# A change to a kernel

A Trainium2 kernel in Tile for eight cores. Each change is traced through the code before it is run; then its result is given, and at the end why.

## The inputs

From the reference program:

~~~python
kernel_name = 'mk_adj_preln_d2_adj_r2_20bb8a'
~~~

The reference program's inputs, by name, type and shape, before any split over the cores:

~~~text
x: bfloat16 [8, 1024, 128]
adj: bfloat16 [1024, 1024]
L0_gnn_Ws: bfloat16 [3, 128, 128]
L0_gnn_bias: bfloat16 [128]
L1_gnn_weight_1: bfloat16 [128, 128, 7]
~~~

## The kernel

This version passes the check below.

~~~python
from concourse import bass, mybir
from concourse.libnrt import (
    TRN2_NUM_CORES_PER_NODE as NODE,
    PhysicalAddress,
    get_dma_mask_from_physical,
    logical_to_physical_core_id,
)
BF = mybir.dt.bfloat16
F32 = mybir.dt.float32
ALU = mybir.AluOpType
ACTF = mybir.ActivationFunctionType
ENG = mybir.EngineType
P = 128
EPS = 1e-5
FLT_MIN = 1.1754944e-38
def input_shard_spec():
    return {"x": (("core_a", "core_b", "hbm"), None, None), "adj": ("hbm", None)}
def kernel(tc, ins, outs):
    nc = tc.nc
    out = outs[0]
    x_in, adj = ins["x"], ins["adj"]
    w0_in, bias_in, w1_in = ins["L0_gnn_Ws"], ins["L0_gnn_bias"], ins["L1_gnn_weight_1"]
    with (
        tc.sbuf_pool(name="sb", bufs=1) as sb,
        tc.psum_pool(name="mmp", bufs=1) as pp,
    ):
        def ps_mm(shape=(P, 512), dt=F32):
            return pp.tile(list(shape), dt, name="mm", tag="mm", bufs=5)
        def ps_tr(shape=(P, 512), dt=F32):
            return pp.tile(list(shape), dt, name="tr", tag="tr", bufs=3)
        x = sb.tile([P, 2, 4, P], BF, name="x")
        x_r = x_in[0].rearrange("(h p c) f -> h p c f", h=2, c=4)
        arow = [sb.tile([P, 1024], BF, name=f"arow{c}") for c in range(4)]
        adj_r = adj.rearrange("(p c) n -> p c n", c=4)
        bias = sb.tile([P, P], BF, name="bias")
        w0 = sb.tile([P, 3, P], BF, name="w0")
        w12 = w0[:, 1:3, :]
        w1 = sb.tile([P, P, 7], BF, name="w1")
        nc.sync.dma_start(out=x[:, 0], in_=x_r[0])
        nc.scalar.dma_start(out=x[:, 1], in_=x_r[1])
        nc.sync.dma_start(out=arow[0][:], in_=adj_r[:, 0, :])
        nc.scalar.dma_start(out=arow[1][:], in_=adj_r[:, 1, :])
        nc.sync.dma_start(out=arow[2][:], in_=adj_r[:, 2, :])
        nc.scalar.preload_act_table(ACTF.Sqrt)
        nc.sync.dma_start(out=bias[:], in_=bias_in.rearrange("(a f) -> a f", a=1).broadcast_to([P, P]))
        nc.sync.dma_start(out=arow[3][:], in_=adj_r[:, 3, :])
        nc.sync.dma_start(out=w0[:], in_=w0_in.rearrange("k f o -> f k o"))
        half_a = nc.scalar.partition_id() % 2
        half_v = nc.vector.partition_id() % 2
        half_g = nc.gpsimd.partition_id() % 2
        ident = sb.tile([P, P], BF, name="ident")
        nc.vector.memset(ident[:], 0.0)
        nc.gpsimd.affine_select(out=ident[:], in_=ident[:], compare_op=ALU.not_equal, fill=1.0,
                                base=0, pattern=[[-1, P]], channel_multiplier=1)
        center = sb.tile([P, P], BF, name="center")
        nc.vector.memset(center[:], -1.0 / P)
        nc.gpsimd.affine_select(out=center[:], in_=center[:], compare_op=ALU.not_equal, fill=1.0 - 1.0 / P,
                                base=0, pattern=[[-1, P]], channel_multiplier=1)
        offd = sb.tile([P, P], BF, name="offd")
        nc.vector.memset(offd[:], 1.0)
        nc.gpsimd.affine_select(out=offd[:], in_=offd[:], compare_op=ALU.not_equal, fill=0.0,
                                base=0, pattern=[[-1, P]], channel_multiplier=1)
        epst = sb.tile([P, 1], F32, name="epst")
        nc.vector.memset(epst[:], EPS)
        ones = sb.tile([P, 1], BF, name="ones")
        nc.vector.memset(ones[:], 1.0)
        warm = sb.tile([P, 512], BF, name="warm")
        nc.vector.memset(warm[:], 0.0)
        def warm_mm(n):
            wps = ps_tr()
            for _ in range(n):
                nc.tensor.matmul(wps[:], lhsT=warm[:, 0:P], rhs=warm[:], start=True, stop=True)
        warm_mm(4)
        at = [sb.tile([P, 8, P], BF, name=f"at{k}") for k in range(8)]
        dm = [sb.tile([P, P], BF, name=f"dm{k}") for k in range(8)]
        gdp = [sb.tile([P, 2, 2, P], BF, name=f"gd{q}") for q in range(4)]
        gd = [gdp[k // 2][:, k % 2] for k in range(8)]
        dd = [sb.tile([P, 2], F32, name=f"dd{q}") for q in range(4)]
        dsc = sb.tile([P, 3, 8], F32, name="dsc")
        dtmp = sb.tile([P, 2, 4], F32, name="dtmp")
        base = [sb.tile([P, 4, P], F32, name=f"base{s}") for s in range(2)]
        x1 = [sb.tile([P, 2, P], F32, name=f"x1{q}") for q in range(4)]
        h0T = sb.tile([P, 8, P], BF, name="h0T")
        xT = sb.tile([P, 8, P], BF, name="xT")
        xb = sb.tile([P, 2, 4, P], F32, name="xb")
        h1T = [sb.tile([P, 2, P], BF, name=f"h1T{q}") for q in range(4)]
        u, cc_, t_, s_ = ([sb.tile([P, 2, P], BF, name=f"{n}{q}") for q in range(4)] for n in "ucts")
        gat = [sb.tile([P, 8, 2, P], BF, name=f"gat{q}") for q in range(4)]
        def blk(m, n, masked):
            if m == n and masked:
                return dm[m][:]
            return at[m][:, (n % 4) + (0 if m // 4 == n // 4 else 4), :]
        class Norm:
            def __init__(self, src, n, tag):
                self.src, self.n = src, n
                self.st = sb.tile([P, n, 6], F32, name=f"st{tag}")
                self.mv = sb.tile([P, n, 2], F32, name=f"mv{tag}")
                self.rs = sb.tile([P, n], F32, name=f"rs{tag}")
                self.nm = sb.tile([P, n], F32, name=f"nm{tag}")
                self.z = sb.tile([P, n, P], BF, name=f"z{tag}")
            def stats(self, c0, c1):
                for c in range(c0, c1):
                    nc.vector.bn_stats(out=self.st[:, c, :], in_=self.src(c))
            def aggr(self):
                for c in range(self.n):
                    nc.vector.bn_aggr(out=self.mv[:, c, :], in_=self.st[:, c, :])
                nc.scalar.activation(out=self.rs[:], in_=self.mv[:, :, 1], func=ACTF.Sqrt, bias=epst[:])
            def scale(self, step):
                if step == 0:
                    nc.vector.reciprocal(self.rs[:], self.rs[:])
                else:
                    nc.vector.scalar_tensor_tensor(out=self.nm[:], in0=self.mv[:, :, 0], scalar=-1.0, in1=self.rs[:],
                                                   op0=ALU.mult, op1=ALU.mult)
            def norm(self, cs, eng):
                for c in cs:
                    if eng == "s":
                        nc.scalar.activation(out=self.z[:, c, :], in_=self.src(c), func=ACTF.Identity,
                                             scale=self.rs[:, c:c + 1], bias=self.nm[:, c:c + 1])
                    else:
                        e = nc.vector if eng == "v" else nc.gpsimd
                        e.tensor_scalar(out=self.z[:, c, :], in0=self.src(c), scalar1=self.rs[:, c:c + 1],
                                        scalar2=self.nm[:, c:c + 1], op0=ALU.mult, op1=ALU.add)
            def transpose(self, tr):
                for c in range(self.n):
                    nc.tensor.transpose(tr[:, c, :], self.z[:, c, :], ident[:])
        shared = [at[k][:] for k in range(4, 8)] + [dd[2][:], dd[3][:]] + [gat[q][:] for q in range(4)]
        with tc.collective(replica_groups=[list(range(8))], shared_outs=shared, sems=14) as cc, tc.manual_schedule():
            def transpose_rows(c):
                tr = ps_mm((P, 8, P), BF)
                src = arow[c][:].rearrange("p (h n j) -> p h j n", h=2, j=4)
                for k in range(8):
                    nc.tensor.transpose(tr[:, k, :], src[:, k // 4, k % 4, :], ident[:])
                return tr
            def evac_rows(c, tr, eng):
                for side in range(2):
                    h = half_v if eng == "v" else half_a
                    off = h * 4 if side == 0 else 4 - h * 4
                    copy = nc.vector.tensor_copy if eng == "v" else nc.scalar.copy
                    copy(at[c][:, 4 * side:4 * side + 4, :], tr[:, bass.ds(off, 4), :])
            def mask_own(c, eng):
                eng.tensor_tensor(out=dm[c][:], in0=at[c][:, c, :], in1=offd[:], op=ALU.mult)
            def send_rows():
                for arm in tc.SwitchCoreId([ENG.Pool], n=NODE):
                    pa = PhysicalAddress.from_phys(arm.pa.phys ^ 1)
                    msgs = [(at[4 + c], at[c], c) for c in range(4)]
                    msgs.insert(3, (dd[2], dd[0], 4))
                    msgs.append((dd[3], dd[1], 5))
                    for dst, src, i in msgs:
                        cc.remote_dma(dst[:], src[:], remote_sem=cc.sems[i], pid=pa.pnc, routing_id=pa.rid,
                                      dma_engine_mask=0xFFFF)
            def recv_rows(c):
                cc.wait_inc(cc.sems[c], 16, acquire=[at[4 + c][:]])
            def mask_rows(c):
                nc.vector.tensor_tensor(out=dm[4 + c][:], in0=at[4 + c][:, c, :], in1=offd[:], op=ALU.mult)
            def deg_mm(kp):
                deg = ps_tr((P, 2), F32)
                for cl in range(2):
                    k = 2 * kp + cl
                    order = [n for n in range(8) if n != k] + [k]
                    for i, n in enumerate(order):
                        nc.tensor.matmul(deg[:, cl:cl + 1], lhsT=blk(k, n, True), rhs=ones[:], start=(i == 0), stop=(i == 7))
                return deg
            def deg_safe(kp, deg):
                b = dtmp[:, 1, 2 * kp:2 * kp + 2]
                nc.vector.tensor_scalar(out=b, in0=deg[:], scalar1=FLT_MIN, scalar2=None, op0=ALU.max)
                nc.scalar.activation(out=b, in_=b, func=ACTF.Sqrt)
            def deg_scale(kp, deg):
                b = dtmp[:, 1, 2 * kp:2 * kp + 2]
                nc.vector.reciprocal(b, b)
                nc.vector.scalar_tensor_tensor(out=dd[kp][:], in0=deg[:], scalar=0.0, in1=b, op0=ALU.is_gt, op1=ALU.mult)
            def with_rstd(kp):
                cs = slice(2 * kp, 2 * kp + 2)
                nc.vector.tensor_tensor(out=dsc[:, 0, cs], in0=dd[kp][:], in1=rstd[:, cs], op=ALU.mult)
            def deg_late(kp):
                cs = slice(2 * kp, 2 * kp + 2)
                nc.vector.tensor_scalar(out=dsc[:, 1, cs], in0=dd[kp][:], scalar1=-1.0, scalar2=None, op0=ALU.mult)
                nc.vector.scalar_tensor_tensor(out=dsc[:, 2, cs], in0=dd[kp][:], scalar=-2.0, in1=dd[kp][:], op0=ALU.mult, op1=ALU.mult)
            def products(kp):
                cw = ps_mm((P, 2, 2, P))
                for cl in range(2):
                    k = 2 * kp + cl
                    nc.tensor.matmul(cw[:, cl].rearrange("p a f -> p (a f)"), lhsT=h0T[:, k, :],
                                     rhs=w12.rearrange("p k o -> p (k o)"), start=True, stop=True)
                return cw
            def scale_products(kp, cw, eng):
                cs = slice(2 * kp, 2 * kp + 2)
                if eng == "v":
                    nc.vector.tensor_tensor(out=gdp[kp][:].rearrange("p c a f -> p c (a f)"), in0=cw[:].rearrange("p c a f -> p c (a f)"),
                                            in1=dsc[:, 0, cs].rearrange("p (c f) -> p c f", f=1).broadcast_to([P, 2, 2 * P]), op=ALU.mult)
                    return
                for cl in range(2):
                    k = 2 * kp + cl
                    if eng[cl] == "s":
                        nc.scalar.activation(out=gd[k], in_=cw[:, cl], func=ACTF.Copy, scale=dsc[:, 0, k:k + 1])
            def base_mm(s):
                pb = ps_tr()
                for c in range(4):
                    nc.tensor.matmul(pb[:, c * P:(c + 1) * P], lhsT=h0T[:, 4 * s + c, :], rhs=w0d[:], start=(c == 0), stop=(c == 3),
                                     skip_group_check=True)
                return pb
            def base_scale(s, pb):
                for c in range(4):
                    k = 4 * s + c
                    nc.scalar.activation(out=base[s][:, c, :], in_=pb[:, c * P:(c + 1) * P], func=ACTF.Copy, scale=rstd[:, k:k + 1])
            def base_add(s):
                nc.vector.tensor_tensor(out=base[s][:], in0=base[s][:], in1=xb[:, s], op=ALU.add)
            class Stage:
                def __init__(self, vec, masked, pre=None):
                    self.vec, self.masked, self.pre = vec, masked, pre
                    self.acc = [None] * 4
                    self.left = [8 + (pre is not None)] * 8
                def _mm(self, m, lhsT, rhs):
                    q = m // 2
                    first = self.acc[q] is None
                    if first:
                        self.acc[q] = ps_mm((P, 2, P))
                    self.left[m] -= 1
                    nc.tensor.matmul(self.acc[q][:, m % 2], lhsT=lhsT, rhs=rhs, start=first, stop=(self.left[m] == 0),
                                     skip_group_check=True)
                def run(self, ms, ns):
                    for n in ns:
                        for m in ms:
                            self._mm(m, blk(m, n, self.masked), self.vec(n))
                def add_pre(self, ms):
                    for m in ms:
                        self._mm(m, h1T[m // 2][:, m % 2, :], self.pre)
            w0d = sb.tile([P, P], BF, name="w0d")
            v = sb.tile([P, 4, P], BF, name="v")
            utmp = [sb.tile([P, 2, P], F32, name=f"utmp{q}") for q in range(4)]
            st0 = sb.tile([P, 8, 6], F32, name="st0")
            mv0 = sb.tile([P, 8, 2], F32, name="mv0")
            rstd = sb.tile([P, 8], F32, name="rstd")
            def stats0(h):
                for c in range(4):
                    nc.vector.bn_stats(out=st0[:, 4 * h + c, :], in_=x[:, h, c, :])
            def xb_half(s):
                off = half_g if s == 0 else 1 - half_g
                nc.gpsimd.tensor_tensor(out=xb[:, s:s + 1], in0=x[:, bass.ds(off, 1)],
                                        in1=bias[:].rearrange("p (a b f) -> p a b f", a=1, b=1).broadcast_to([P, 1, 4, P]), op=ALU.add)
            def center_mm(s):
                pc = ps_tr()
                nc.tensor.matmul(pc[:], lhsT=center[:], rhs=xT[:, 4 * s:4 * s + 4].rearrange("p c n -> p (c n)"), start=True, stop=True)
                return pc
            def center_relu(s, pc):
                nc.scalar.activation(out=h0T[:, 4 * s:4 * s + 4].rearrange("p c n -> p (c n)"), in_=pc[:], func=ACTF.Relu)
            def aggr0(ks):
                for k in ks:
                    nc.vector.bn_aggr(out=mv0[:, k, :], in_=st0[:, k, :])
            sd0 = sb.tile([P, 8], F32, name="sd0")
            xps = ps_tr((P, 8, P), BF)
            for k in range(8):
                nc.tensor.transpose(xps[:, k, :], x[:, k // 4, k % 4, :], ident[:])
            stats0(0)
            nc.vector.tensor_copy(xT[:, 0:4], xps[:, bass.ds(half_v * 4, 4)])
            nc.scalar.copy(xT[:, 4:8], xps[:, bass.ds(4 - half_a * 4, 4)])
            stats0(1)
            aggr0(range(4))
            tr0 = transpose_rows(0)
            pc0 = center_mm(0)
            evac_rows(0, tr0, "s")
            center_relu(0, pc0)
            tr1 = transpose_rows(1)
            pc1 = center_mm(1)
            evac_rows(1, tr1, "v")
            mask_own(0, nc.vector)
            mask_own(1, nc.vector)
            tr2 = transpose_rows(2)
            evac_rows(2, tr2, "s")
            center_relu(1, pc1)
            aggr0(range(4, 8))
            tr3 = transpose_rows(3)
            d0 = deg_mm(0)
            evac_rows(3, tr3, "v")
            deg_safe(0, d0)
            mask_own(2, nc.vector)
            mask_own(3, nc.vector)
            nc.scalar.activation(out=sd0[:], in_=mv0[:, :, 1], func=ACTF.Sqrt, bias=epst[:])
            deg_scale(0, d0)
            for s in range(2):
                off = half_v * 4 if s == 0 else 4 - half_v * 4
                nc.vector.reciprocal(rstd[:, 4 * s:4 * s + 4], sd0[:, bass.ds(off, 4)])
            with_rstd(0)
            cw0, cw1 = products(0), products(1)
            d1 = deg_mm(1)
            warm_mm(1)
            scale_products(0, cw0, "s-")
            deg_safe(1, d1)
            scale_products(0, cw0, "-s")
            cw2 = products(2)
            nc.vector.tensor_tensor(out=w0d[:], in0=w0[:, 0, :], in1=w0[:, 2, :], op=ALU.subtract)
            G = Stage(lambda n: gd[n][:, 1, :], True)
            G.run([0, 1, 2, 3], [0])
            pb0 = base_mm(0)
            G.run([0, 1, 2, 3], [1])
            deg_scale(1, d1)
            with_rstd(1)
            send_rows()
            for c in range(3):
                recv_rows(c)
            cc.wait_inc(cc.sems[4], 16, acquire=[dd[2][:]])
            recv_rows(3)
            cc.wait_inc(cc.sems[5], 16, acquire=[dd[3][:]])
            nc.gpsimd.memset(w1[:, 0:1, :], 0.0)
            nc.sync.dma_start(out=w1[:], in_=w1_in[:])
            scale_products(1, cw1, "v")
            with_rstd(2)
            cw3 = products(3)
            scale_products(2, cw2, "ss")
            pb1 = base_mm(1)
            G.run([0, 1, 2, 3], [2, 3])
            mask_rows(0)
            mask_rows(1)
            G.run([0, 1, 2, 3], [4, 5])
            with_rstd(3)
            scale_products(3, cw3, "v")
            mask_rows(2)
            mask_rows(3)
            base_scale(0, pb0)
            base_scale(1, pb1)
            for s in range(2):
                xb_half(s)
            base_add(0)
            for k in range(3):
                nc.gpsimd.tensor_tensor(out=v[:, 3 - k, :], in0=w1[:, :, 3 - k], in1=w1[:, :, 6 - k], op=ALU.add)
            nc.gpsimd.tensor_copy(v[:, 0, :], w1[:, :, 0])
            G.run([4, 5], [0, 1, 2, 3, 4, 5])
            G.run([6, 7], [0, 1, 2, 3, 4, 5])
            for kp in range(4):
                deg_late(kp)
            def u_evac(q):
                acc = G.acc[q]
                if q % 2 == 0:
                    for cl in range(2):
                        k = 2 * q + cl
                        nc.vector.scalar_tensor_tensor(out=u[q][:, cl, :], in0=acc[:, cl], scalar=dsc[:, 2, k:k + 1],
                                                       in1=gd[k][:, 0, :], op0=ALU.mult, op1=ALU.add)
                else:
                    for cl in range(2):
                        k = 2 * q + cl
                        nc.scalar.activation(out=utmp[q][:, cl, :], in_=acc[:, cl], func=ACTF.Copy, scale=dsc[:, 2, k:k + 1])
                    eng = nc.gpsimd if q == 1 else nc.vector
                    for cl in range(2):
                        eng.tensor_tensor(out=u[q][:, cl, :], in0=utmp[q][:, cl, :], in1=gd[2 * q + cl][:, 0, :], op=ALU.add)
            for q in range(4):
                G.run([2 * q, 2 * q + 1], [6, 7])
                u_evac(q)
            def pairs(tiles):
                return lambda n: tiles[n // 2][:, n % 2, :]
            U = Stage(pairs(u), True)
            nb = [Norm(lambda c, q=q: x1[q][:, c, :], 2, f"b{q}") for q in range(4)]
            def x1_mm(ms):
                U.run(ms, [0, 1, 2, 4, 3, 5, 6, 7])
            def x1_pair(q, prev=None):
                for cl in range(2):
                    k = 2 * q + cl
                    nc.vector.scalar_tensor_tensor(out=x1[q][:, cl, :], in0=U.acc[q][:, cl], scalar=dsc[:, 1, k:k + 1],
                                                   in1=base[k // 4][:, k % 4, :], op0=ALU.mult, op1=ALU.add)
                if prev is not None:
                    nb[prev].scale(0)
                nb[q].stats(0, 1)
                if prev is not None:
                    nb[prev].scale(1)
                nb[q].stats(1, 2)
            def x1_norm(q):
                nb[q].norm([0], "s")
                nb[q].norm([1], "g")
            def h1_t(q):
                tr = ps_tr((P, 2, P), BF)
                nb[q].transpose(tr)
                nc.scalar.activation(out=h1T[q][:], in_=tr[:], func=ACTF.Relu)
            def hv3(q):
                pc = ps_tr((P, 2, P))
                for cl in range(2):
                    nc.tensor.matmul(pc[:, cl], lhsT=h1T[q][:, cl, :], rhs=v[:, 3, :], start=True, stop=True)
                nc.scalar.copy(cc_[q][:], pc[:])
            C = Stage(pairs(cc_), False, v[:, 2, :])
            everym = range(8)
            base_add(1)
            lo, hi = range(4), range(4, 8)
            x1_mm([0, 1])
            x1_pair(0)
            nb[0].aggr()
            x1_mm([2, 3])
            x1_pair(1, 0)
            x1_norm(0)
            nb[1].aggr()
            x1_mm([4, 5])
            x1_mm([6])
            h1_t(0)
            x1_mm([7])
            x1_pair(2, 1)
            x1_norm(1)
            hv3(0)
            nb[2].aggr()
            h1_t(1)
            x1_pair(3, 2)
            x1_norm(2)
            C.run(lo, [0])
            C.run(hi, [0])
            hv3(1)
            nb[3].aggr()
            C.run(lo, [1])
            C.run(hi, [1])
            h1_t(2)
            nb[3].scale(0)
            nb[3].scale(1)
            x1_norm(3)
            C.run(lo, [2])
            C.run(hi, [2])
            hv3(2)
            C.run(lo, [3])
            h1_t(3)
            C.run(hi, [3])
            C.run(lo, [4])
            hv3(3)
            C.run(hi, [4])
            C.run(everym, [5])
            def copy_pair(dst, acc, q):
                if q % 2 == 0:
                    nc.scalar.copy(dst[:], acc[:])
                else:
                    nc.vector.tensor_copy(dst[:], acc[:])
            for q in range(4):
                C.add_pre([2 * q, 2 * q + 1])
                C.run([2 * q, 2 * q + 1], [6, 7])
                copy_pair(t_[q], C.acc[q], q)
            T = Stage(pairs(t_), False, v[:, 1, :])
            for q in range(4):
                T.add_pre([2 * q, 2 * q + 1])
                T.run([2 * q, 2 * q + 1], range(8))
                copy_pair(s_[q], T.acc[q], q)
            S = Stage(pairs(s_), False, v[:, 0, :])
            o_r = out.rearrange("b n f -> (b n) f")
            def finish(q):
                nc.vector.tensor_tensor(out=gat[q][:, 0], in0=S.acc[q][:], in1=x1[q][:], op=ALU.add)
            for q in range(4):
                S.add_pre([2 * q, 2 * q + 1])
                S.run([2 * q, 2 * q + 1], range(8))
                finish(q)
            for arm in tc.SwitchCoreId([ENG.Pool, ENG.SP, ENG.Activation], n=4 * NODE):
                r = arm.logical % 8
                ph = [logical_to_physical_core_id(arm.logical - r + i, arm.node_id_4, trn_type="TRN2") for i in range(8)]
                pa = PhysicalAddress.from_phys(ph[0])
                masks = [get_dma_mask_from_physical(ph[i], ph[0]) for i in range(1, 8)]
                counts = [bin(m).count("1") for m in masks]
                for q in range(4):
                    side, cols = q // 2, slice((q % 2) * 2 * P, (q % 2) * 2 * P + 2 * P)
                    if r != 0:
                        cc.remote_dma(gat[q][:, r], gat[q][:, 0], remote_sem=cc.sems[6 + 2 * q + r // 4], pid=pa.pnc,
                                      routing_id=pa.rid, dma_engine_mask=masks[r - 1])
                    else:
                        for far, eng in ((0, nc.sync), (1, nc.scalar)):
                            cc.wait_inc(cc.sems[6 + 2 * q + far], sum(counts[3:] if far else counts[:3]),
                                        acquire=[gat[q][:, 4 * far:4 * far + 4]])
                            for g in (2 * far, 2 * far + 1):
                                row = g * 2048 + side * 512
                                step = 512 if side else 1536
                                o = o_r[row:row + step + 512].rearrange("(h p c) f -> p h (c f)", c=4, p=P)
                                nh = (step + 512) // 512
                                eng.dma_start(out=o[:, 0:nh:nh - 1, cols], in_=gat[q][:, 2 * g:2 * g + 2].rearrange("p e c f -> p e (c f)"))
~~~

## The check

Each version is built for the chip and then run in the instruction-level simulator with its race detector on. The run must end, and the outputs must be finite and agree with the reference within bounds. A version can fail by a data race, a semaphore race, a deadlock, NaN or inf, wrong values, a read of memory that it has not written, or a refusal by the build. The simulator fills memory that was never written with NaN and refuses most reads of bytes that still belong to an earlier tile. Tile gives a tile its slot at its first write; tiles of one tag take their slots in the order in which the code first writes them, while other ready work may be reordered; a deadlock over slots is found when the kernel is built.

## Change 1, to the kernel above

~~~diff
--- before.py
+++ after.py
@@ -75,7 +75,7 @@
         dm = [sb.tile([P, P], BF, name=f"dm{k}") for k in range(8)]
         gdp = [sb.tile([P, 2, 2, P], BF, name=f"gd{q}") for q in range(4)]
         gd = [gdp[k // 2][:, k % 2] for k in range(8)]
-        dd = [sb.tile([P, 2], F32, name=f"dd{q}") for q in range(4)]
+        dd = [sb.tile([P, 4], F32, name=f"dd{q}") for q in range(2)]
         dsc = sb.tile([P, 3, 8], F32, name="dsc")
         dtmp = sb.tile([P, 2, 4], F32, name="dtmp")
         base = [sb.tile([P, 4, P], F32, name=f"base{s}") for s in range(2)]
@@ -123,7 +123,7 @@
             def transpose(self, tr):
                 for c in range(self.n):
                     nc.tensor.transpose(tr[:, c, :], self.z[:, c, :], ident[:])
-        shared = [at[k][:] for k in range(4, 8)] + [dd[2][:], dd[3][:]] + [gat[q][:] for q in range(4)]
+        shared = [at[k][:] for k in range(4, 8)] + [dd[1][:]] + [gat[q][:] for q in range(4)]
         with tc.collective(replica_groups=[list(range(8))], shared_outs=shared, sems=14) as cc, tc.manual_schedule():
             def transpose_rows(c):
                 tr = ps_mm((P, 8, P), BF)
@@ -143,8 +143,7 @@
                 for arm in tc.SwitchCoreId([ENG.Pool], n=NODE):
                     pa = PhysicalAddress.from_phys(arm.pa.phys ^ 1)
                     msgs = [(at[4 + c], at[c], c) for c in range(4)]
-                    msgs.insert(3, (dd[2], dd[0], 4))
-                    msgs.append((dd[3], dd[1], 5))
+                    msgs.append((dd[1], dd[0], 4))
                     for dst, src, i in msgs:
                         cc.remote_dma(dst[:], src[:], remote_sem=cc.sems[i], pid=pa.pnc, routing_id=pa.rid,
                                       dma_engine_mask=0xFFFF)
@@ -152,31 +151,26 @@
                 cc.wait_inc(cc.sems[c], 16, acquire=[at[4 + c][:]])
             def mask_rows(c):
                 nc.vector.tensor_tensor(out=dm[4 + c][:], in0=at[4 + c][:, c, :], in1=offd[:], op=ALU.mult)
-            def deg_mm(kp):
-                deg = ps_tr((P, 2), F32)
-                for cl in range(2):
-                    k = 2 * kp + cl
+            def deg_mm(deg, ks):
+                for k in ks:
                     order = [n for n in range(8) if n != k] + [k]
                     for i, n in enumerate(order):
-                        nc.tensor.matmul(deg[:, cl:cl + 1], lhsT=blk(k, n, True), rhs=ones[:], start=(i == 0), stop=(i == 7))
-                return deg
-            def deg_safe(kp, deg):
-                b = dtmp[:, 1, 2 * kp:2 * kp + 2]
-                nc.vector.tensor_scalar(out=b, in0=deg[:], scalar1=FLT_MIN, scalar2=None, op0=ALU.max)
-                nc.scalar.activation(out=b, in_=b, func=ACTF.Sqrt)
-            def deg_scale(kp, deg):
-                b = dtmp[:, 1, 2 * kp:2 * kp + 2]
-                nc.vector.reciprocal(b, b)
-                nc.vector.scalar_tensor_tensor(out=dd[kp][:], in0=deg[:], scalar=0.0, in1=b, op0=ALU.is_gt, op1=ALU.mult)
-            def with_rstd(kp):
-                cs = slice(2 * kp, 2 * kp + 2)
-                nc.vector.tensor_tensor(out=dsc[:, 0, cs], in0=dd[kp][:], in1=rstd[:, cs], op=ALU.mult)
-            def deg_late(kp):
-                cs = slice(2 * kp, 2 * kp + 2)
-                nc.vector.tensor_scalar(out=dsc[:, 1, cs], in0=dd[kp][:], scalar1=-1.0, scalar2=None, op0=ALU.mult)
-                nc.vector.scalar_tensor_tensor(out=dsc[:, 2, cs], in0=dd[kp][:], scalar=-2.0, in1=dd[kp][:], op0=ALU.mult, op1=ALU.mult)
-            def products(kp):
-                cw = ps_mm((P, 2, 2, P))
+                        nc.tensor.matmul(deg[:, k:k + 1], lhsT=blk(k, n, True), rhs=ones[:], start=(k == 0 and i == 0),
+                                         stop=(i == 7), skip_group_check=True)
+            def deg_scale(deg):
+                safe, pos = dtmp[:, 0], dtmp[:, 1]
+                nc.vector.tensor_scalar(out=safe, in0=deg[:], scalar1=FLT_MIN, scalar2=None, op0=ALU.max)
+                nc.scalar.activation(out=safe, in_=safe, func=ACTF.Sqrt)
+                nc.vector.scalar_tensor_tensor(out=pos, in0=deg[:], scalar=0.0, in1=rstd[:, 0:4], op0=ALU.is_gt, op1=ALU.mult)
+                nc.vector.reciprocal(safe, safe)
+                nc.vector.tensor_tensor(out=dsc[:, 0, 0:4], in0=pos, in1=safe, op=ALU.mult)
+                nc.vector.scalar_tensor_tensor(out=dd[0][:], in0=deg[:], scalar=0.0, in1=safe, op0=ALU.is_gt, op1=ALU.mult)
+            def deg_late(s):
+                cs = slice(4 * s, 4 * s + 4)
+                nc.vector.tensor_scalar(out=dsc[:, 1, cs], in0=dd[s][:], scalar1=-1.0, scalar2=None, op0=ALU.mult)
+                nc.vector.scalar_tensor_tensor(out=dsc[:, 2, cs], in0=dd[s][:], scalar=-2.0, in1=dd[s][:], op0=ALU.mult, op1=ALU.mult)
+            def products(kp, ps):
+                cw = ps((P, 2, 2, P))
                 for cl in range(2):
                     k = 2 * kp + cl
                     nc.tensor.matmul(cw[:, cl].rearrange("p a f -> p (a f)"), lhsT=h0T[:, k, :],
@@ -265,56 +259,42 @@
             mask_own(0, nc.vector)
             mask_own(1, nc.vector)
             tr2 = transpose_rows(2)
+            aggr0(range(4, 8))
             evac_rows(2, tr2, "s")
+            nc.scalar.activation(out=sd0[:], in_=mv0[:, :, 1], func=ACTF.Sqrt, bias=epst[:])
             center_relu(1, pc1)
-            aggr0(range(4, 8))
             tr3 = transpose_rows(3)
-            d0 = deg_mm(0)
             evac_rows(3, tr3, "v")
-            deg_safe(0, d0)
             mask_own(2, nc.vector)
             mask_own(3, nc.vector)
-            nc.scalar.activation(out=sd0[:], in_=mv0[:, :, 1], func=ACTF.Sqrt, bias=epst[:])
-            deg_scale(0, d0)
+            deg = ps_tr((P, 4), F32)
+            deg_mm(deg, [0, 1])
+            cw0 = products(0, ps_mm)
+            deg_mm(deg, [2, 3])
+            cw1, cw2, cw3 = products(1, ps_mm), products(2, ps_mm), products(3, ps_tr)
             for s in range(2):
                 off = half_v * 4 if s == 0 else 4 - half_v * 4
                 nc.vector.reciprocal(rstd[:, 4 * s:4 * s + 4], sd0[:, bass.ds(off, 4)])
-            with_rstd(0)
-            cw0, cw1 = products(0), products(1)
-            d1 = deg_mm(1)
-            warm_mm(1)
-            scale_products(0, cw0, "s-")
-            deg_safe(1, d1)
-            scale_products(0, cw0, "-s")
-            cw2 = products(2)
+            deg_scale(deg)
+            scale_products(0, cw0, "ss")
+            scale_products(1, cw1, "v")
             nc.vector.tensor_tensor(out=w0d[:], in0=w0[:, 0, :], in1=w0[:, 2, :], op=ALU.subtract)
+            pb0 = base_mm(0)
             G = Stage(lambda n: gd[n][:, 1, :], True)
-            G.run([0, 1, 2, 3], [0])
-            pb0 = base_mm(0)
-            G.run([0, 1, 2, 3], [1])
-            deg_scale(1, d1)
-            with_rstd(1)
+            G.run([0, 1, 2, 3], [0, 1, 2, 3])
             send_rows()
-            for c in range(3):
+            for c in range(4):
                 recv_rows(c)
-            cc.wait_inc(cc.sems[4], 16, acquire=[dd[2][:]])
-            recv_rows(3)
-            cc.wait_inc(cc.sems[5], 16, acquire=[dd[3][:]])
+            cc.wait_inc(cc.sems[4], 16, acquire=[dd[1][:]])
             nc.gpsimd.memset(w1[:, 0:1, :], 0.0)
             nc.sync.dma_start(out=w1[:], in_=w1_in[:])
-            scale_products(1, cw1, "v")
-            with_rstd(2)
-            cw3 = products(3)
+            nc.vector.tensor_tensor(out=dsc[:, 0, 4:8], in0=dd[1][:], in1=rstd[:, 4:8], op=ALU.mult)
             scale_products(2, cw2, "ss")
+            scale_products(3, cw3, "v")
             pb1 = base_mm(1)
-            G.run([0, 1, 2, 3], [2, 3])
-            mask_rows(0)
-            mask_rows(1)
             G.run([0, 1, 2, 3], [4, 5])
-            with_rstd(3)
-            scale_products(3, cw3, "v")
-            mask_rows(2)
-            mask_rows(3)
+            for c in range(4):
+                mask_rows(c)
             base_scale(0, pb0)
             base_scale(1, pb1)
             for s in range(2):
@@ -325,8 +305,8 @@
             nc.gpsimd.tensor_copy(v[:, 0, :], w1[:, :, 0])
             G.run([4, 5], [0, 1, 2, 3, 4, 5])
             G.run([6, 7], [0, 1, 2, 3, 4, 5])
-            for kp in range(4):
-                deg_late(kp)
+            for s in range(2):
+                deg_late(s)
             def u_evac(q):
                 acc = G.acc[q]
                 if q % 2 == 0:
~~~

### Trace

1. The diff, in order.
 - `dd`: four [P, 2] tiles become two [P, 4] F32 tiles.
 - `shared`: `dd[2]` and `dd[3]` are replaced by `dd[1]`.
 - `send_rows`: one dd message, on `cc.sems[4]`. Index 5 is dropped.
 - `deg_mm` fills columns of one [P, 4] PSUM tile and starts only at k=0, i=0.
 - `deg_safe` and `with_rstd` are removed. `deg_scale` now uses `dtmp[:, 0]`, `dtmp[:, 1]` and `rstd[:, 0:4]`.
 - `deg_late` takes a half. `products` takes the pool function.
 - The `sd0` Sqrt and `aggr0(range(4, 8))` move earlier.
 - All four products come before any scaling, with `cw3` in tag "tr". `warm_mm(1)` is removed.
 - G runs n=0..3 together, the waits run 0..4, and the masks come in one loop.

2. Names. Could a removed or reshaped name still be called? `deg_late` is called as `for s in range(2)`. `with_rstd`, `deg_safe`, `d0` and `d1` have no callers left. `dd` is indexed only 0 and 1. `rstd` is assigned before `deg_scale(deg)` is called. The names resolve.

3. Semaphores. `msgs` is now at[0..3] on 0..3, then `(dd[1], dd[0], 4)`. The waits are `recv_rows(c)` for 0..3, then `cc.wait_inc(cc.sems[4], 16, acquire=[dd[1][:]])`. Each semaphore gets one message and one wait of 16. The output gather uses `6 + 2 * q + r // 4`, which runs from 6 to 13, so sems[5] is idle and nothing aliases. Every core sends before it waits, so a pair cannot block each other. That closes both sharing and mutual waiting.

4. Does anything write the remotely written `dd[1]` locally, or alter `dd[0]` while it is being sent? The only local write is `out=dd[0][:]` in `deg_scale`, once, before `send_rows`. `deg_late` only reads both. The local readers of `dd[1]` are the `dsc[:, 0, 4:8]` multiply and `deg_late(1)`, both coded after the acquire. `dd[1]` stands in `shared`. No unordered pair remains.

5. Accumulation bits in `deg`. The tile is 16 bytes per partition in one bank. Trip k=0: order [1..7, 0], and i=0 has start True, which clears the bank's bits on all four quadrants and writes column 0; i=1..7 add to it. Trip k=1, i=0: start is False; is column 1's bit stale? The Trainium skill says `first_mm` clears the whole bank's bits, and later groups in disjoint columns find theirs clear and overwrite. Column 1 was not written since, so it overwrites and then adds seven times. Trips k=2 and k=3 do the same in columns 2 and 3. `products(0, ps_mm)` comes between them, but its starts land in another bank, since two live tiles never share one. All four sums are right.

6. Operands of those matmuls: k=0 and 1 need dm[0] and dm[1], masked earlier; k=2 and 3 need dm[2] and dm[3], whose `mask_own` lines come before `deg_mm`. at[3] comes from `evac_rows(3, tr3, "v")`, also before. Each has its writer.

7. Slots of tag "mm" (5). First writes: tr0..tr3 in slots 0-3, cw0 in 4, cw1 and cw2 after tr0 and tr1 are evacuated, G.acc[0] and acc[1] after tr2 and tr3, acc[2] after cw0, acc[3] after cw1, U's first after cw2. Could PE wait on a release that needs later PE work? tr0..tr3 are freed by the ACT and DVE evacuations, all coded before `deg_mm`. cw0 is freed by the two ACT scalings, which need `dsc` from `deg`, finished on PE by then. cw1 is freed by DVE `scale_products(1, cw1, "v")`. cw2 needs the peer's dd[0], which the peer sends without anything from this point. U's later tiles follow the G evacuations in turn. No cycle.

8. Slots of tag "tr" (3). Order: warm, xps, pc0, pc1, deg, cw3, pb0, pb1. deg takes the place of xps, freed by the two xT copies. cw3 takes that of pc0, freed by `center_relu(0, pc0)`. pb0 takes that of pc1, freed by `center_relu(1, pc1)`. pb1 takes deg's, freed by the last read in `deg_scale`. Is `w0d` in time for pb0? It is on DVE right after `scale_products(1, ...)`, whose inputs (cw1, dsc) come before pb0 on PE. The later h1_t and hv3 tiles need cw3, pb0 and pb1 drained; `scale_products(3)` and both `base_scale` calls come before them. cw3 is 2·2·128·4 = 2048 bytes, exactly one bank. No stall lasts for ever.

9. Moved statistics. ACT runs evac 2, the sd0 Sqrt, then `center_relu(1)`. The Sqrt reads all eight `mv0` entries; 0..3 and 4..7 are now both aggregated in lines above it, and `stats0(1)` precedes them. DVE before `aggr0(4..8)` has evac 1 and masks 0 and 1, which need tr1 and ACT's evac 0, and neither needs the Sqrt. Written before read.

10. `deg_scale` arithmetic. safe = max(deg, FLT_MIN), square root, reciprocal, at most about 9e18 and finite. pos = (deg>0)·rstd, dsc0 = pos·safe, dd[0] = (deg>0)·safe. For deg = 0 this gives 0. The old form was dd·rstd, the same product regrouped. `rstd[:, 0:4]` is written just above with off = half·4, so it is the own half. Each DVE instruction has one PSUM tensor at most, and outputs are F32 in SBUF. `safe` and `pos` are disjoint halves of `dtmp`. Does the in-place Sqrt race with DVE's pos instruction? pos does not touch `safe`, and the reciprocal depends on the Sqrt through the tile. Legal and equal in value.

11. Column maps. `dsc[:, 0, 4:8]` = dd[1]·rstd[:, 4:8]; the peer's columns 0..3 are this core's k=4..7, as at[4+c] is the peer's at[c]. cw2 uses columns 4, 5 and cw3 uses 6, 7. `deg_late(0)` covers 0:4 and `deg_late(1)` 4:8, all before `u_evac`. Nothing is left unwritten.

12. Stage G counts. Each m in 0..3 gets n=0..3, then 4,5, then 6,7: eight, so `left` ends at 0. m in 4..7 gets six plus two. gd[0..3] are scaled before the first run and gd[4], gd[5] before `[4, 5]`. dm[4..7] are masked in the new loop before `G.run([4, 5], ...)`. The start is once per acc bank, and unwritten columns overwrite. The removed `warm_mm(1)` feeds no reader.

13. Weighing: no fault was met. The riskiest new access is the four degree columns in one bank with a single start; `start=(k == 0 and i == 0)` on the first matmul of the bank closes it. The second is cw3 in tag "tr", closed by `center_relu(0, pc0)` draining early. The forecast is that the version builds, runs to its end and agrees with the reference.

Verdict before the run: it passes the check (chance of passing: 88 in 100).

### Result

The version passed the check.

## Why change 1 passed

A near version read memory that it had not written, or went out of bounds:

~~~text
concourse.bass_interp.WorkerFailure: Worker process crashed during simulation: 1 (exit code 1), 2 (exit code 1), 3 (exit code 1), 4 (exit code 1), 5 (exit code 1), 6 (exit code 1), 7 (exit code 1), 8 (exit code 1)
Worker 1 raised RuntimeError: Attempt to read data for sbuf tensor mv0_216 (id: 82) accessed memory that's partially uninitialized
(The other workers' errors are in this exception's `raised`, and on stderr.)
~~~

From that version to this one:

~~~diff
--- before.py
+++ after.py
@@ -260,9 +260,9 @@
             mask_own(1, nc.vector)
             tr2 = transpose_rows(2)
+            aggr0(range(4, 8))
             evac_rows(2, tr2, "s")
             nc.scalar.activation(out=sd0[:], in_=mv0[:, :, 1], func=ACTF.Sqrt, bias=epst[:])
             center_relu(1, pc1)
             tr3 = transpose_rows(3)
-            aggr0(range(4, 8))
             evac_rows(3, tr3, "v")
             mask_own(2, nc.vector)
~~~

The easiest place to break was the moved Sqrt. `nc.scalar.activation(out=sd0[:], in_=mv0[:, :, 1], func=ACTF.Sqrt, bias=epst[:])` reads all eight entries of `mv0`, while `aggr0(range(4))` fills only entries 0 to 3. Entries 4 to 7 come from `aggr0(range(4, 8))`, which this version writes after `tr2 = transpose_rows(2)`, above the Sqrt.

In the near version that call stood after `tr3 = transpose_rows(3)`, below the Sqrt. Dependencies follow the order of the code, so nothing made the Sqrt wait for a later write. Its run stopped with "Attempt to read data for sbuf tensor mv0_216 (id: 82) accessed memory that's partially uninitialized", which fits half of `mv0` being written. The message names the tensor, not the instruction; the Sqrt is the only reader of `mv0` in the kernel.

The rule comes from the check as stated: a read of memory that was never written fails. The move of `aggr0` is the only difference between the two versions, and the pass shows it suffices.

The shared degree bank also holds: one `start=(k == 0 and i == 0)` clears the bank's bits, and the later columns find theirs clear and overwrite, as the Trainium skill's PSUM page states.

The trace in hindsight. Step 9 decided it: it finds both `aggr0` calls above the Sqrt, with `stats0(1)` before them, which is the order the near version lacked. Step 5 closes the shared bank by the right rule.

The slot order of step 7 holds: `G.run([0, 1, 2, 3], [0, 1, 2, 3])` opens two accumulators, one per pair, and they follow tr2 and tr3 as it says. The weighing is less sharp: step 13 ranks the degree columns and `cw3` as riskiest and passes over the Sqrt move of step 9.

The pass settles the slot doubts at the build and the semaphore doubts in the simulator; no run on the chip is shown.

To carry over. When a read of a whole tile is moved earlier, check that every call filling a part of that tile, here both `aggr0` halves, still stands above it in the code.
